# A change to a kernel

A Trainium2 kernel in raw Bass. Each change is traced through the code before it is run; then its result is given, and at the end why.

## The inputs

The reference program's inputs, by name, type and shape:

~~~text
x: float32 [8, 224, 512]
ctx_1024: float32 [8, 750, 512]
L0_attn_Wq: float32 [512, 512]
L0_attn_Wk: float32 [512, 512]
L0_attn_Wv: float32 [512, 512]
L0_attn_Wo: float32 [512, 512]
L0_attn_G1: float32 [512, 32]
L0_attn_G2: float32 [32, 512]
L0_attn_gamma: float32 [512]
L0_attn_beta: float32 [512]
L0_attn_theta: float32 [16, 1, 32]
L0_xattn_w_q: float32 [512, 512]
L0_xattn_w_kv: float32 [512, 1024]
L0_xattn_w_proj: float32 [512, 512]
L0_xattn_w_rel: float32 [1, 16]
L0_ffn_w_gate: float32 [2048, 512]
L0_ffn_w_up: float32 [2048, 512]
L0_ffn_w_down: float32 [512, 2048]
~~~

## The kernel

This version passes the check below. Parts that the changes do not touch are left out, as marked.

~~~python
import math
from contextlib import ExitStack
from dataclasses import dataclass
import concourse.bass as bass
from concourse import mybir
F32 = mybir.dt.float32
F32R = mybir.dt.float32r
BF16 = mybir.dt.bfloat16
I32 = mybir.dt.int32
ALU = mybir.AluOpType
ACT = mybir.ActivationFunctionType
AX = mybir.AxisListType
P = 128
D = 512
# ... lines 15 to 21 left out
DMA = 16
MAGIC = 12582912.0
# ... lines 24 to 28 left out
def wait_count(eng, sem, value):
    if not (isinstance(value, int) and value <= 0):
        eng.wait_ge(sem, value)
def wait_apart(eng, sem, value, passed):
    eng.wait_ge(sem, value)
    eng.sem_inc(passed, 1)
# ... lines 35 to 57 left out
def self_attention(nc, sems, x, Wq, Wk, Wv, Wo, G1, G2, gamma, beta, theta, x1, ffn_weights, w_tern, w_scales, shared, ahead):
# ... lines 59 to 68 left out
    TINY = 1e-5
    QMAX = 127.0
    ctx_rows, xa_weights, w_rel, k_rows, q_rows = (ahead[n] for n in ("context", "weights", "w_rel", "k_rows", "q_rows"))
    S = ctx_rows.shape[1]
# ... lines 73 to 76 left out
    with ExitStack() as ctx:
        sb = lambda name, shape, dt=F32: ctx.enter_context(nc.sbuf_tensor("sa_" + name, shape, dt))
        ps = lambda name, shape: ctx.enter_context(nc.psum_tensor("sa_" + name, shape, F32))
        sem = lambda name: sems.enter_context(nc.semaphore("sa_" + name))
# ... lines 81 to 85 left out
        cs = sb("cs", [P, 2, NG, N])
        x_raw = sb("x_raw", [T, NT, D])
        xn = sb("xn", [T, NT, D])
# ... lines 89 to 121 left out
        magic = shared["magic"]
# ... lines 123 to 127 left out
        bias = own(0, 4 * N).bitcast(F32R).rearrange("h (c n) -> h c n", c=4)
# ... lines 129 to 151 left out
        dve_passed, pool_passed = sem("dve_passed"), sem("pool_passed")
# ... lines 153 to 182 left out
        def sync(sp):
# ... lines 184 to 221 left out
            def store_rows():
                sp.wait_ge(bias_step, 6)
                for r in range(HG):
                    sp.dma_start(k_rows[r:r + 1, r], one_row).then_inc(rows_out, DMA)
                    for js in (slice(0, r), slice(r + 1, HG)):
# ... lines 227 to 232 left out
                sp.dma_start(q_rows[HG:2 * HG].rearrange("r h n -> h r n"), bias.bitcast(F32)).then_inc(rows_out, DMA)
# ... lines 234 to 263 left out
        def gpsimd(pool):
# ... lines 265 to 267 left out
            nc.gpsimd.memset(magic[:, 0:1], MAGIC).then_inc(const_made, 1)
            nc.gpsimd.memset(magic[:, 1:2], -MAGIC).then_inc(const_made, 1)
# ... lines 270 to 276 left out
            def rstd(b, mv, ve, rs, ready, veps, done, eps=EPS):
                wait_apart(pool, ready, NT * (b + 1), pool_passed)
                nc.gpsimd.tensor_scalar(ve[:], mv[:, :, 1], eps, None, ALU.add).then_inc(veps, 1)
                pool.wait_ge(veps, b + 1)
                nc.gpsimd.tensor_tensor(rs[:], ve[:], eps_half[:], ALU.pow).then_inc(done, 1)
            def add_beta(b):
                pool.wait_ge(res_in, DMA * (b + 1))
                pool.wait_ge(o_ready, NT * b)
                for t in range(NT):
                    add = nc.gpsimd.tensor_tensor(x_sum[:, t], x_res[:, t], beta_b[:], ALU.add)
                add.then_inc(beta_added, 1)
# ... lines 288 to 291 left out
            def clip_weights(unit):
# ... lines 293 to 297 left out
                nc.gpsimd.tensor_scalar(fw[r], fw[r], w_inv[:, n:n + 1], MAGIC, ALU.mult, ALU.add).then_inc(fw_clipped, 1)
                pool.wait_ge(fw_clipped, 2 * unit + 1)
                nc.gpsimd.tensor_scalar(fw[r], fw[r], MAGIC + 1.0, MAGIC - 1.0, ALU.min, ALU.max).then_inc(fw_clipped, 1)
            def split_gate_weights():
                pool.wait_ge(small_in, (1 + HG) * DMA)
                whole = HG - 1
                for i in range(2):
                    for k in range(KT):
                        wide = g1_raw[:, k].unsqueeze(1).broadcast_to([P, whole, HD])
                        nc.gpsimd.tensor_scalar(g1[:, i, k, 0:whole * HD].rearrange("p (r e) -> p r e", r=whole), wide, 1.0, None, ALU.mult)
                nc.gpsimd.memset(g1[:, 1, :, whole * HD:P].bitcast(F32), 0.0)
                nc.gpsimd.tensor_scalar(g2[:], g2_raw[:], 1.0, None, ALU.mult).then_inc(g_split, 1)
                pool.wait_ge(g_split, 1)
                nc.gpsimd.tensor_tensor(g1[:, 0, :, whole * HD:P], g1_raw[:], g1[:, 1, :, 0:HD].bitcast(F32),
                                        ALU.subtract).then_inc(g_split, 1)
# ... lines 313 to 330 left out
            for m, n in enumerate((1, 0)):
                pool.wait_ge(xw_hi, m + 1)
                nc.gpsimd.tensor_tensor(w_lo[:, n], xa_raw[:, n], w_hi[:, n].bitcast(F32), ALU.subtract).then_inc(xw_lo, 1)
# ... lines 334 to 336 left out
        def scalar(act):
# ... lines 338 to 340 left out
            def turn_x(half, b, u):
                filled(act, f"X{half}", u)
# ... lines 343 to 345 left out
                ks = slice(2 * half, 2 * half + 2)
                nc.scalar.activation(xT_hi[:, ks], bank[place[f"X{half}"]][:, 0:2 * N].rearrange("p (k n) -> p k n", k=2),
                                     ACT.Copy).then_inc(xT_hi_ready, 1)
            def silu(g, b, u):
                n = NG * b + g
                r = place[f"QK{g}"]
                filled(act, f"QK{g}", u)
                if not (isinstance(b, int) and b == 0 and g < 2):
                    act.wait_ge(rot_ready, n - 1)
                nc.scalar.activation(sq[:, g % 2], bank[r][:, 0:2 * N].rearrange("p (a n) -> p a n", a=2),
                                     ACT.Silu).then_inc(read[r], 1)
# ... lines 357 to 364 left out
            def split_o(half, b):
                act.wait_ge(attended, NG * b + 2 * half + 2)
                gs = slice(2 * half, 2 * half + 2)
                nc.scalar.activation(oT_hi[:, gs], psO[:, 0:2 * N].rearrange("p (g n) -> p g n", g=2),
                                     ACT.Copy).then_inc(oT_hi_ready, 1)
            def gate(b, u):
                for t in range(NT):
# ... lines 372 to 375 left out
                    nc.scalar.activation(sg[:, t], bank[r][0:T, :], ACT.Tanh, scale=0.5).then_inc(read[r], 1)
# ... lines 377 to 380 left out
            def finish_ternary(unit):
                act.wait_ge(fw_clipped, 2 * unit + 2)
                wait_count(act, tern_stored[unit % 2], DMA * (unit // 2))
                nc.scalar.activation(tern[unit % 2][:], fw[unit % RAWS], ACT.Identity, bias=magic[:, 1:2]).then_inc(tern_made, 1)
# ... lines 385 to 394 left out
            def project_next(b, u):
                for g in range(3):
                    silu(g, b + 1, u)
# ... lines 398 to 400 left out
                silu(3, b + 1, u)
# ... lines 402 to 422 left out
            silu(0, 0, u)
            silu(1, 0, u)
            split_weight(3)
            act.wait_ge(table_step, 10)
            nc.scalar.activation(cs[:], angle[:], ACT.Sin).then_inc(table_sin, 1)
            silu(2, 0, u)
            copy_v(0, 0, u)
            silu(3, 0, u)
# ... lines 431 to 440 left out
        def vector(dve):
# ... lines 442 to 450 left out
            def normalise(b):
                dve.wait_ge(x_meanvar, NT * (b + 1))
                dve.wait_ge(x_rstd, b + 1)
                for t in range(NT):
                    V.tensor_scalar(xn[:, t], x_raw[:, t], x_mv[:, t, 0:1], x_rs[:, t:t + 1], ALU.subtract,
                                    ALU.mult).then_inc(xn_ready, 1)
            def turn_x(half, b):
                dve.wait_ge(xT_hi_ready, 2 * b + half + 1)
                r = place[f"X{half}"]
                ks = slice(2 * half, 2 * half + 2)
                V.tensor_tensor(xT_lo[:, ks], bank[r][:, 0:2 * N].rearrange("p (k n) -> p k n", k=2),
                                xT_hi[:, ks].bitcast(F32), ALU.subtract).then_inc(read[r], 1)
            def rotate(g, b, u):
# ... lines 464 to 466 left out
                V.tensor_tensor(q_rot[:, g], sq[:, g % 2, 0].unsqueeze(1).broadcast_to([P, 2, N]), cs[:, :, g], ALU.mult)
                V.tensor_tensor(k_rot[:, g], sq[:, g % 2, 1].unsqueeze(1).broadcast_to([P, 2, N]), cs[:, :, g],
                                ALU.mult).then_inc(rot_ready, 1)
            def mask_energies(g, b):
# ... lines 471 to 473 left out
                V.tensor_tensor(et[:, g % 2], psE[0:T, :, 0:TRI], mask[:].unsqueeze(1).broadcast_to([T, HG, TRI]),
                                ALU.mult).then_inc(masked, 1)
            def split_o(half, b):
                dve.wait_ge(oT_hi_ready, 2 * b + half + 1)
                gs = slice(2 * half, 2 * half + 2)
                V.tensor_tensor(oT_lo[:, gs], psO[:, 0:2 * N].rearrange("p (g n) -> p g n", g=2),
                                oT_hi[:, gs].bitcast(F32), ALU.subtract).then_inc(oT_lo_ready, 1)
            def gate_output(t, b, u, gated):
# ... lines 482 to 485 left out
                V.scalar_tensor_tensor(out=y[:, t], in0=sg[:, t], scalar=1.0, in1=bank[r][0:T, :], op0=ALU.add,
                                       op1=ALU.mult).then_inc(read[r], 1)
# ... lines 488 to 491 left out
            def centre_output(b):
# ... lines 493 to 495 left out
                for t in range(NT):
                    dve.wait_ge(y_meanvar, NT * b + t + 1)
                    V.scalar_tensor_tensor(out=y[:, t], in0=y[:, t], scalar=y_mv[:, t, 0:1], in1=gamma_b[:],
                                           op0=ALU.subtract, op1=ALU.mult).then_inc(y_scaled, 1)
            def finish_output(b):
# ... lines 501 to 503 left out
                for t in range(NT):
                    dve.wait_ge(y_scaled, NT * b + t + 1)
                    V.scalar_tensor_tensor(out=o[:, t], in0=y[:, t], scalar=y_rs[:, t:t + 1], in1=x_sum[:, t],
                                           op0=ALU.mult, op1=ALU.add).then_inc(o_ready, 1)
            def split_t(b):
                dve.wait_ge(t4_hi_ready, b + 1)
                rows = slice(HD, 2 * HD)
                V.tensor_tensor(t4[rows, :], bank["A"][rows, 0:N], t4[rows, :].bitcast(F32), ALU.subtract).then_inc(read["A"], 1)
# ... lines 512 to 517 left out
            def make_angles():
# ... lines 519 to 521 left out
                for g in range(NG):
                    last = V.tensor_scalar(angle[:, 1, g], pos[:], theta_c[:, g:g + 1], None, ALU.mult)
                last.then_inc(table_step, 1)
            def make_turns():
                dve.wait_ge(table_step, 4)
                for c in range(2):
                    last = V.tensor_scalar(turns[:, c], angle[:, 1], 1 / two_pi, 0.25 if c == 0 else 0.0, ALU.mult, ALU.add)
                last.then_inc(table_step, 1)
            def round_turns():
                dve.wait_ge(table_step, 5)
                V.tensor_scalar(turns[:], turns[:], MAGIC, -MAGIC, ALU.add, ALU.add).then_inc(table_step, 1)
            def reduce_angles(n):
# ... lines 534 to 537 left out
                V.scalar_tensor_tensor(out=angle2, in0=turns2, scalar=-part, in1=before, op0=ALU.mult,
                                       op1=ALU.add).then_inc(table_step, 1)
            def clip_angles():
                dve.wait_ge(table_step, 9)
                LIMIT = 3.1415925
                V.tensor_scalar(angle[:, 0], angle[:, 0], math.pi / 2, LIMIT, ALU.add, ALU.min)
                V.tensor_scalar(angle[:, 1], angle[:, 1], -LIMIT, LIMIT, ALU.max, ALU.min).then_inc(table_step, 1)
            def split_weight(n):
                dve.wait_ge(w_split_hi, n + 1)
                V.tensor_tensor(w_lo[:, n], w_raw[:, n % 2], w_hi[:, n].bitcast(F32), ALU.subtract).then_inc(w_split_lo, 1)
            def split_gate_rows():
                dve.wait_ge(g_split, 1)
                rows = slice(2 * HD, 3 * HD)
                V.tensor_tensor(g2[rows, :], g2_raw[rows, :], g2[rows, :].bitcast(F32), ALU.subtract).then_inc(g_split, 1)
            def add_sums():
                dve.wait_ge(fw_summed, UNITS_W)
                V.tensor_reduce(w_abs, fw_sum[:].rearrange("p (n t) -> p n t", n=3), AX.X, ALU.add).then_inc(w_added, 1)
            def weight_scales(u):
                filled(dve, "S", u)
                V.tensor_scalar(w_mean, bank[place["S"]][:, 0:3], 1.0 / (PARTS_W * P * WC), TINY, ALU.mult,
                                ALU.max).then_inc(read[place["S"]], 1)
                taken(dve, "S", u)
                V.reciprocal(w_inv, w_mean).then_inc(w_scaled, 1)
                V.tensor_scalar(w_deq, w_mean, 1.0 / QMAX, None, ALU.mult).then_inc(w_scaled, 1)
# ... lines 562 to 599 left out
            def make_rows():
# ... lines 601 to 603 left out
                V.tensor_scalar(one_row, key_i, 0.0, 1.0, ALU.mult, ALU.add)
                V.tensor_scalar(zero_row, key_i, 0.0, None, ALU.mult)
                V.tensor_copy(xpos, xpos_i).then_inc(bias_step, 1)
                V.tensor_scalar(wr[:, 1:2], wr[:, 0:1], -1.0, None, ALU.mult).then_inc(bias_step, 1)
            def make_bias():
                dve.wait_ge(bias_step, 2)
                for c, (src, col) in enumerate(((ones[HD:HD + H, 0:1].broadcast_to([H, N]), 1), (xpos, 0))):
                    V.tensor_scalar(bias[:, 2 * c], src, wr[:, col:col + 1], None, ALU.mult).then_inc(bias_step, 1)
                for c, (src, col) in enumerate(((ones[HD:HD + H, 0:1].broadcast_to([H, N]), 1), (xpos, 0))):
                    dve.wait_ge(bias_step, 4)
                    V.scalar_tensor_tensor(out=bias[:, 2 * c + 1], in0=src, scalar=wr[:, col:col + 1], in1=bias[:, 2 * c].bitcast(F32),
                                           op0=ALU.mult, op1=ALU.subtract).then_inc(bias_step, 1)
# ... lines 616 to 651 left out
        def tensor(pe):
# ... lines 653 to 658 left out
            def transpose_x(half, b, u):
                pe.wait_ge(xn_ready, NT * (b + 1))
                out = free(f"X{half}", u)
                for k in (0, 1):
                    for t in range(NT):
                        c = k * N + t * T
                        last = M.transpose(out[:, c:c + T], xn[:, t, (2 * half + k) * P:(2 * half + k + 1) * P], ident[0:T, 0:T])
                done(last, f"X{half}")
# ... lines 667 to 689 left out
            def energies(g, b):
                pe.wait_ge(rot_ready, NG * b + g + 1)
                wait_count(pe, masked, NG * b + g)
                for t in range(NT):
                    cols = slice(0, N) if t == 0 else slice(N, TRI)
                    for c in range(2):
                        for j in range(HG):
                            own = slice(HD * j, HD * (j + 1))
# ... lines 698 to 700 left out
            def attend(g, b, v_uses):
# ... lines 702 to 708 left out
                for t in range(NT):
                    es = slice(0, N) if t == 0 else slice(N, TRI)
# ... lines 711 to 759 left out
                    M.matmul(psE[:, 0, 0:P], ones[:], ones[:], start=True, stop=True)
            pe.wait_ge(const_made, CONSTS)
            u = uses(0)
            pe.wait_ge(theta_in, DMA)
            M.transpose(psO[:, 0:NG], theta_rows, ident[0:NG, 0:NG]).then_inc(table_step, 1)
            keep_busy(18)
            transpose_x(0, 0, u)
            transpose_x(1, 0, u)
            keep_busy(7)
            for g in range(3):
                project_qk(g, 0, u)
            pe.wait_ge(w_split_lo, 3)
            project_v(0, 0, u)
            project_qk(3, 0, u)
            project_v(1, 0, u)
            pe.wait_ge(g_split, 3)
            project_t(0, u)
            iteration(0, uses(1), uses(0), first=True)
            pe.wait_ge(w_split_lo, 4)
            iteration(1, uses(2, 1), uses(1))
            for b in range(2, B - 1):
                iteration(b, uses(2, b), uses(2, b - 1))
            iteration(B - 1, uses(3), uses(2, B - 2), last=True)
            def last_output(t):
                project_o(t, B - 1, uses(4))
            def banks_read():
                taken(pe, "G1", uses(3))
                for t in range(NT):
                    taken(pe, f"Y{t}", uses(4))
            return last_output, banks_read
        return SelfAttention(sync, gpsimd, scalar, vector, tensor, masked, attended, o_ready, stored, tern_made, tern_stored, w_scaled,
                             ctx_in, xw_in, xw_lo)
def ternary_ffn(nc, sems, ctx, places, x2, x2_stored, inner, turned, w_deq, out):
    rows = x2.shape[0] * x2.shape[1]
    TILES = rows // P
    WHOLE = (rows - x2.shape[1]) // P
    I = inner
    CW = 512
    NC = I // CW
    IT = I // P
    HALF = IT // 2
    QMAX = 127.0
    TINY = 1e-5
    sb = lambda name, shape, dt=F32: ctx.enter_context(nc.sbuf_tensor("ff_" + name, shape, dt))
    sem = lambda name: sems.enter_context(nc.semaphore("ff_" + name))
    ident, magic, eps_half = places["ident"], places["magic"], places["eps_half"]
    take = lambda name, first, size, dt=F32: places[name][:, first:first + size].bitcast(dt) if dt != F32 else places[name][:, first:first + size]
    gu_T = [[half.rearrange("p (k i) -> p k i", k=KT) for half in turned[n]] for n in range(2)]
    down_T = [half.rearrange("p (k d) -> p k d", d=D) for half in turned[2]]
    x_raw = take("x", 0, D)
    x_st = sb("x_st", [P, 6])
    x_mv = sb("x_mv", [P, 2])
    x_ve = sb("x_ve", [P, 1])
    x_rs = sb("x_rs", [P, 1])
    xn = take("x", D, D)
    x_big = sb("x_big", [P, 1])
    x_amax = sb("x_amax", [P, 1])
    x_inv = sb("x_inv", [P, 1])
    x_scale = sb("x_scale", [P, 1])
    xm = take("x", 2 * D, D)
    xq = take("x", 3 * D, D // 2, BF16)
    xq_T = take("sums", 0, D // 2, BF16).rearrange("p (k c) -> p k c", k=KT)
    deq = sb("deq", [P, 3])
    gate = take("packed_q", 0, 2 * CW).rearrange("p (a c) -> p a c", a=2)
    h = take("packed_k", 0, I).rearrange("p (a c) -> p a c", a=NC)
    h_big = sb("h_big", [P, NC])
    h_max = sb("h_max", [P, 1])
    h_amax = sb("h_amax", [P, 1])
    h_inv = sb("h_inv", [P, 1])
    h_scale = sb("h_scale", [P, 1])
    hm = take("context", 0, I).rearrange("p (a c) -> p a c", a=NC)
    hq = take("context", I, I // 2, BF16).rearrange("p (a c) -> p a c", a=NC)
    hq_T = take("context", I + I // 2, I // 2, BF16).rearrange("p (k c) -> p k c", k=IT)
    x_res = take("context", 2 * I, D)
    y = take("context", 2 * I + D, D)
    psS, psM, psO, psR = places["banks"]
    spare, = (n for n in range(3) if n not in places["output_banks"])
    psG, psU = [psM[:, 0], psS[:, 0]], [psM[:, 1], psS[:, 1]]
    psX = psR[:, spare].bitcast(BF16)
    psT = [psR[:, n].bitcast(BF16) for n in places["output_banks"]]
# ... lines 840 to 852 stand in the diff
    x_rows = x2.rearrange("b n d -> (b n) d").rearrange("(i p) d -> i p d", p=P)
    out_rows = out.rearrange("b n d -> (b n) d").rearrange("(i p) d -> i p d", p=P)
    is_first = lambda i: isinstance(i, int) and i == 0
    LAST = TILES - 1
    is_last = lambda i: isinstance(i, int) and i == LAST
    def sync(sp):
        def load_x(i):
            if not is_first(i):
                sp.wait_ge(xn_ready, i)
            sp.dma_start(x_raw[:], x_rows[i]).then_inc(x_in, DMA)
        def load_residual(i):
            if not is_first(i):
                sp.wait_ge(y_ready, i)
            sp.dma_start(x_res[:], x_rows[i]).then_inc(res_in, DMA)
# ... lines 867 to 873 stand in the diff
                                       hq[:, cs].rearrange("p a c -> p (a c)")).then_inc(hq_turned[half], DMA)
        def first_x():
            sp.wait_ge(*places["x_read"])
            sp.wait_ge(x2_stored, 2 * DMA)
            load_x(0)
        def second_x():
            load_x(1)
        def rest():
            sp.wait_ge(x2_stored, (x2.shape[0] - 1) * DMA)
            sp.wait_ge(*places["context_read"])
            load_x(2)
            load_residual(0)
            for i in range(TILES - 1):
                if i + 3 == WHOLE:
# ... lines 888 to 896 stand in the diff
        def rstd(i):
            wait_apart(pool, x_meanvar, i + 1, pool_passed)
            nc.gpsimd.tensor_scalar(x_ve[:], x_mv[:, 1:2], EPS, None, ALU.add).then_inc(x_veps, 1)
            pool.wait_ge(x_veps, i + 1)
            nc.gpsimd.tensor_tensor(x_rs[:], x_ve[:], eps_half[:], ALU.pow).then_inc(x_rstd, 1)
        def normalise(i):
            if not is_first(i):
                pool.wait_ge(xm_ready, i)
            wait_apart(pool, x_rstd, i + 1, pool_passed)
            nc.gpsimd.tensor_scalar(xn[:], x_raw[:], x_mv[:, 0:1], x_rs[:], ALU.subtract, ALU.mult).then_inc(xn_ready, 1)
        def round_x(i):
            if not is_first(i):
                pool.wait_ge(xq_ready, i)
# ... lines 910 to 915 stand in the diff
        def normalised(i):
            rstd(i)
# ... lines 918 to 935 stand in the diff
        def copy_turned_x(i):
# ... lines 937 to 943 stand in the diff
                act.wait_ge(h_ready, NC * i + c - 1)
            nc.scalar.activation(gate[:, c % 2], psG[c % 2], ACT.Silu, scale=deq[:, 0:1]).then_inc(gate_ready, 1)
        def copy_turned_h(half):
            act.wait_ge(h_turned, half + 1)
            act.wait_ge(hq_T_ready, half)
            nc.scalar.activation(hq_T[:, half * HALF:(half + 1) * HALF].rearrange("p k c -> p (k c)"), psT[half],
                                 ACT.Copy).then_inc(hq_T_ready, 1)
        def round_hidden(i, half):
            act.wait_ge(h_scale_ready, i + 1)
            if is_first(i) or is_last(i):
# ... lines 954 to 977 stand in the diff
                copy_turned_x(i + 2)
        def program():
            for c in range(NC):
                silu(0, c)
            copy_turned_x(1)
            body(0, True)
            with act.Fori(1, TILES - 2) as i:
                body(i, True)
            body(TILES - 2, False)
            round_hidden(LAST, 1)
            copy_turned_h(1)
        return copy_turned_x, program
    def vector(dve):
        V = nc.vector
        def statistics(i):
            dve.wait_ge(x_in, DMA * (i + 1))
            V.bn_stats(x_st[:], x_raw[:]).then_inc(x_stats, 1)
            wait_apart(dve, x_stats, i + 1, dve_passed)
# ... lines 996 to 1019 stand in the diff
            V.tensor_scalar(deq[:, 0:2], w_deq[:, 0:2], x_amax[:], None, ALU.mult).then_inc(deq_ready, 1)
        def down_dequantiser(i):
            dve.wait_ge(h_amax_ready, i + 1)
            wait_count(dve, y_ready, i)
            V.tensor_scalar(deq[:, 2:3], w_deq[:, 2:3], h_amax[:], None, ALU.mult).then_inc(down_deq_ready, 1)
        def hidden(i, c):
# ... lines 1026 to 1031 stand in the diff
            if not is_first(i):
                dve.wait_ge(hm_ready, 2 * i - 2 + c // 2 + 1)
            V.scalar_tensor_tensor(out=h[:, c], in0=psU[c % 2], scalar=deq[:, 1:2], in1=gate[:, c % 2],
                                   op0=ALU.mult, op1=ALU.mult).then_inc(h_ready, 1)
        def largest_hidden(i, c):
            dve.wait_ge(h_ready, NC * i + c + 1)
            V.tensor_reduce(h_big[:, c:c + 1], h[:, c], AX.X, ALU.max, apply_absolute_value=True).then_inc(h_big_ready, 1)
# ... lines 1039 to 1045 stand in the diff
            dve.wait_ge(res_in, DMA * (i + 1))
            wait_count(dve, stored, DMA * i)
            V.scalar_tensor_tensor(out=y[:], in0=psY[:], scalar=deq[:, 2:3], in1=x_res[:], op0=ALU.mult,
                                   op1=ALU.add).then_inc(y_ready, 1)
        def round_first_half(i):
            dve.wait_ge(h_scale_ready, i + 1)
            cs = slice(0, NC // 2)
            V.tensor_scalar(hm[:, cs], h[:, cs], h_scale[:], MAGIC, ALU.mult, ALU.add).then_inc(hm_ready, 1)
        def finish_hidden(i, half):
# ... lines 1055 to 1061 stand in the diff
            V.tensor_copy(hq_T[:, 0:HALF].rearrange("p k c -> p (k c)"), psT[0]).then_inc(hq_T_ready, 1)
        def scaled(i):
# ... lines 1064 to 1076 stand in the diff
            if ahead:
                statistics(i + 3)
# ... lines 1079 to 1086 stand in the diff
            hidden(1, 2)
            round_x(2)
            statistics(3)
# ... lines 1090 to 1096 stand in the diff
            round_x(1)
            hidden(0, 2)
            statistics(2)
            hidden(0, 3)
            input_dequantisers(1)
            hidden_scale(0)
            round_first_half(0)
            multiply(1, 0)
        def rest(take_outputs):
            largest_hidden(1, 0)
            down_dequantiser(0)
            second_half_of_second_tile(take_outputs)
            with dve.Fori(1, TILES - 3) as i:
                body(i, True, True)
            body(TILES - 3, True, False)
            body(TILES - 2, False, False)
            round_first_half(LAST)
            add_residual(LAST - 1)
            down_dequantiser(LAST)
            for half in range(2):
                finish_hidden(LAST, half)
            copy_first_half(LAST)
            add_residual(LAST)
        return statistics, scaled, round_first, first_tile, rest
    def tensor(pe):
        M = nc.tensor
        def turn_x(i):
            if is_first(i):
                pe.wait_ge(*places["spare_read"])
            pe.wait_ge(xq_ready, i + 1)
            wait_count(pe, xq_T_ready, i)
            for k in range(KT):
                last = M.transpose(psX[:, k * P:(k + 1) * P], xq[:, k * P:(k + 1) * P], ident[:])
            last.then_inc(xq_turned, 1)
        def gate_up(i, c):
            if is_first(i) and c % 2 == 0:
                pe.wait_ge(*places["gate_up_placed"][c // 2])
            if c == 0:
                pe.wait_ge(xq_T_ready, i + 1)
            if not (is_first(i) and c < 2):
                pe.wait_ge(h_ready, NC * i + c - 1)
            for w, bank in enumerate((psG, psU)):
# ... lines 1139 to 1147 stand in the diff
            last.then_inc(h_turned, 1)
        def down(i, half):
            if is_first(i) and half == 0:
                pe.wait_ge(*places["down_placed"])
            if half == 0:
                wait_count(pe, y_ready, i)
            if is_last(i):
                pe.wait_ge(hq_T_ready, half + 1)
            else:
                pe.wait_ge(hq_turned[half], DMA * (i + 1))
            for m in range(HALF):
                k = half * HALF + m
                last = M.matmul(psY[:], hq_T[:, k], down_T[half][:, m], start=k == 0, stop=k == IT - 1)
            if half == 1:
                last.then_inc(y_full, 1)
        def body(i, prep, outputs=None):
            for c in range(NC):
                gate_up(i + 1, c)
            if outputs is not None:
                outputs()
            down(i, 0)
            if prep:
                turn_x(i + 2)
            down(i, 1)
        def rest(outputs):
            for c in range(1, NC):
                gate_up(0, c)
            turn_x(1)
            body(0, True, outputs)
            with pe.Fori(1, TILES - 2) as i:
                body(i, True)
            body(TILES - 2, False)
            for full_read, count in places["outputs_read"]:
                pe.wait_ge(full_read, count)
            for half in range(2):
                turn_hidden(TILES - 1, half)
            for half in range(2):
                down(TILES - 1, half)
        return turn_x, gate_up, rest
    return sync, gpsimd, scalar, vector, tensor
def cross_attention(nc, sems, sa, x1, ctx_rows, k_rows, q_rows, x2, shared, w_tern, w_deq, out):
    B, N, _ = x1.shape
    S = ctx_rows.shape[1]
    T = N // NT
    KB = 125
    NK = S // KB
    SEG = S // 2 + 1
    OVER = 2 * SEG - S
    NB = NK // 2
    C_FIRST = 2
    PARTS = 3 * HD
    ROW_SHIFT = PARTS
    ROW_BIAS = PARTS + HG
    ROWS = ROW_BIAS + 4
    SCALE = HD ** -0.5
    DEN = 256
    UNITS = NB * HG
    SUMS = NK - 1
    LAST_STEP = UNITS - HG
    HALVES = 2 * NT * HG
    BEATS = 16
    EXP_BANKS = 2
    PROJ_BANKS = 3
    counts = (2, 1, 1, 1, 1, 1, 1, 2, 2, 1, 2, 1)
    halves_at = [range(sum(counts[:k]), sum(counts[:k + 1])) for k in range(BEATS)]
    unit_at = [(k // HG, k % HG) if k < UNITS else None for k in range(BEATS)]
    attend_at = {5: 0, 9: 1, 13: 2}
    DENOMINATORS_AT = 2
    TURN_AT = 12
    last_counts = (3, 2, 0, 1, 1, 2, 1, 2, 2, 1, 1)
    last_halves_at = [range(sum(last_counts[:k]), sum(last_counts[:k + 1])) for k in range(BEATS)]
    LAST_SLOT = NG * B - 1
    SHORT = LAST_SLOT - 2
    PART_SUMS = 3
    halves_of = lambda n: last_halves_at if n > SHORT else halves_at
    sums_of = lambda n: SUMS if n < NG * (B - 1) else PART_SUMS if n <= SHORT else 0
    summed_before = lambda n: sum(sums_of(m) for m in range(n))
    I = w_tern[0].shape[0]
    PIECES = 4
    parts_of = {"V": 3, "K": 3, "Y": 3, "q": 1, "r": 1, "X": 1}
# ... lines 1228 to 1275 left out
    with ExitStack() as ctx:
        sb = lambda name, shape, dt=F32: ctx.enter_context(nc.sbuf_tensor("xa_" + name, shape, dt))
        ps = lambda name, shape: ctx.enter_context(nc.psum_tensor("xa_" + name, shape, F32))
        sem = lambda name: sems.enter_context(nc.semaphore("xa_" + name))
        ident, ones, magic, w_hi, w_lo, space = (shared[n] for n in ("ident", "ones", "magic", "w_hi", "w_lo", "space"))
# ... lines 1281 to 1289 left out
        xn_all = sb("xn", [P, NT, D])
        xn = xn_all[0:T]
# ... lines 1292 to 1325 left out
        dve_passed, pool_passed, sp_passed = sem("dve_passed"), sem("pool_passed"), sem("sp_passed")
# ... lines 1327 to 1347 left out
        ffn_places = {"ident": ident_b, "magic": magic, "eps_half": ffn_eps, "sums": sum_space,
# ... lines 1349 to 1353 left out
                      "passed": (dve_passed, pool_passed),
# ... lines 1355 to 1362 left out
        def _(sp):
            def load_x(b):
# ... lines 1365 to 1368 left out
                sp.dma_start(xn[:], x1_rows[b]).then_inc(x_in, DMA)
# ... lines 1370 to 1385 left out
            def pack_queries(b, pair):
# ... lines 1387 to 1390 left out
                gs = slice(2 * pair, 2 * pair + 2)
# ... lines 1392 to 1459 left out
        def _(pool):
            def clear_shift(b, s):
                wait_apart(pool, st_full, UNITS * (NG * b + s + 1), pool_passed)
                nc.gpsimd.memset(q4[ROW_SHIFT:ROW_SHIFT + HG, s].bitcast(F32), 0.0).then_inc(shift_cleared, 1)
                pool.wait_ge(shift_cleared, NG * b + s + 1)
            def rstd(b):
                wait_apart(pool, x_meanvar, NT * (b + 1), pool_passed)
                nc.gpsimd.tensor_scalar(x_ve[:], x_mv[:, :, 1], EPS, None, ALU.add).then_inc(x_veps, 1)
# ... lines 1468 to 1470 left out
            def split_heads(b, s):
                n = NG * b + s
                if s == 0 and b >= 1:
                    for what in ("Y0", "Y1"):
                        wait_apart(pool, full[bank_of[what, b - 1]], use_of[what, b - 1], pool_passed)
                wait_apart(pool, o_ready, n + 1, pool_passed)
                nc.gpsimd.tensor_scalar(oT_hi[:, s], o_f[:], 1.0, None, ALU.mult).then_inc(oT_hi_ready, 1)
                pool.wait_ge(oT_hi_ready, n + 1)
                nc.gpsimd.tensor_tensor(oT_lo[:, s], o_f[:], oT_hi[:, s].bitcast(F32), ALU.subtract).then_inc(oT_ready, 1)
                pool.wait_ge(oT_ready, n + 1)
            def sum_keys(b, s):
                n = NG * b + s
                wait_count(pool, den_full, n)
                for m in range(sums_of(n)):
                    i, a = divmod(m + 1, 2)
                    tile = pT[:, (s + i) % 2, :, a * N:(a + 1) * N]
                    if m in (0, 1, 3):
                        wait_apart(pool, exp_done, UNITS * n + HG * (i + 1), pool_passed)
# ... lines 1489 to 1491 left out
                    nc.gpsimd.tensor_tensor(p_sum[:], before, tile, ALU.add).then_inc(p_summed, 1)
# ... lines 1493 to 1501 left out
            def load_context(b, piece):
# ... lines 1503 to 1506 left out
                tiles = (slice(0, C_FIRST), slice(C_FIRST, NK))[piece]
                pool.dma_start(cv[:, b % 2, tiles],
                               ctx_rows[b].rearrange("(a p) d -> p a d", p=KB)[:, tiles]).then_inc(c_in, DMA)
            def store(b):
                for what in ("Y0", "Y1"):
                    pool.wait_ge(read[bank_of[what, b]], use_of[what, b])
                pool.dma_start(x2_rows[b], x_res[:]).then_inc(stored, DMA)
# ... lines 1514 to 1528 left out
            nc.gpsimd.tensor_tensor(w_lo[:, 3], w_raw[:, 1], w_hi[:, 3].bitcast(F32), ALU.subtract).then_inc(w_split_lo, 1)
            rstd(1)
            load_context(1, 1)
            for b in range(B):
                for s in range(NG):
                    if (b, s) != (0, 0):
                        split_heads(*((b, s - 1) if s > 0 else (b - 1, NG - 1)))
                    if s == 1 and b >= 1:
                        store(b - 1)
# ... lines 1538 to 1556 left out
            ffn_rest(lambda: store(B - 1))
        @block.scalar
        def _(act):
            def copy(out, in_, scale=1.0):
                return nc.scalar.activation(out, in_, ACT.Copy, scale=scale)
# ... lines 1562 to 1564 left out
            def take(what, b):
# ... lines 1566 to 1580 left out
                elif what[0] == "X":
# ... lines 1582 to 1630 left out
        def _(dve):
            V = nc.vector
            def statistics(b):
                dve.wait_ge(x_in, DMA * (b + 1))
                for t in range(NT):
                    V.bn_stats(x_st[:, t], xn[:, t]).then_inc(x_stats, 1)
# ... lines 1637 to 1639 left out
            def normalise(b):
                dve.wait_ge(x_meanvar, NT * (b + 1))
                dve.wait_ge(x_rstd, b + 1)
                for t in range(NT):
                    V.tensor_scalar(xn[:, t], xn[:, t], x_mv[:, t, 0:1], x_rs[:, t:t + 1], ALU.subtract,
                                    ALU.mult).then_inc(xn_ready, 1)
            def take(what, b):
# ... lines 1647 to 1650 left out
                if what[0] == "Y":
# ... lines 1652 to 1654 left out
                    V.tensor_tensor(x_res[:, t], src[0:T, :], x_res[:, t], ALU.add).then_inc(read[r], 1)
                    return
                dve.wait_ge(high[r], high_of[what, b])
                if what[0] == "K":
                    seg = "ab".index(what[2])
                    cols = slice(seg * SEG, (seg + 1) * SEG)
                    src, hi, lo = src[:, 0:SEG], k_st[:, 0, cols], k_st[:, 1, cols]
                elif what[0] == "r":
                    cols = slice(int(what[1]) * KB, (int(what[1]) + 1) * KB)
                    src, hi, lo = src[:, 0:KT * KB].rearrange("p (k n) -> p k n", k=KT), cT_hi[:, :, cols], cT_lo[:, :, cols]
                elif what[0] == "X":
                    seg = "ab".index(what[1])
                    ks = slice(2 * seg, 2 * seg + 2)
                    src, hi, lo = src[:, 0:2 * N].rearrange("p (k n) -> p k n", k=2), xT_hi[:, ks], xT_lo[:, ks]
                else:
                    g = int(what[1])
                    V.scalar_tensor_tensor(out=q_st[:, g, 1], in0=src[:, 0:N], scalar=SCALE, in1=q_st[:, g, 0].bitcast(F32),
                                           op0=ALU.mult, op1=ALU.subtract).then_inc(read[r], 1)
                    return
                V.tensor_tensor(lo, src, hi.bitcast(F32), ALU.subtract).then_inc(read[r], 1)
            def reduce_half(n, half):
# ... lines 1676 to 1681 left out
                V.tensor_reduce(m_part[:, t, jj, seg:seg + 1], psM[0:T, seg, 0:SEG], AX.X, ALU.max).then_inc(mx_read, 1)
            def join_maxima(n):
                dve.wait_ge(mx_read, HALVES * (n + 1))
                V.tensor_reduce(m_neg[:], m_part[:], AX.X, ALU.max, negate=True).then_inc(maxima_ready, 1)
            def divide(b, s):
# ... lines 1687 to 1691 left out
                V.reciprocal(den[:], psO[:, DEN:DEN + N]).then_inc(den_ready, 1)
                dve.wait_ge(den_ready, n + 1)
                wait_count(dve, oT_ready, n)
                V.tensor_tensor(o_f[:], psO[:, 0:N], den[:], ALU.mult).then_inc(o_ready, 1)
            def split_weight(n):
                dve.wait_ge(w_split_hi, n - 1)
                V.tensor_tensor(w_lo[:, n], w_raw[:, n % 2], w_hi[:, n].bitcast(F32), ALU.subtract).then_inc(w_split_lo, 1)
# ... lines 1699 to 1756 left out
        def _(pe):
            M = nc.tensor
            def do(what, b, part):
# ... lines 1760 to 1783 left out
                elif what[0] == "X":
# ... lines 1785 to 1787 left out
                    for k in (0, 1):
                        for t in range(NT):
                            last = M.transpose(out[:, k * N + t * T:k * N + (t + 1) * T],
                                               xn[:, t, (2 * seg + k) * P:(2 * seg + k + 1) * P], ident[0:T, 0:T])
# ... lines 1792 to 1931 left out
def decoder_layer(nc, x, context, Wq, Wk, Wv, Wo, G1, G2, gamma, beta, theta, w_q, w_kv, w_proj, w_rel,
# ... lines 1933 to 1935 left out
    with ExitStack() as sems:
        w_scales = [sems.enter_context(nc.sbuf_tensor("w_" + n, [P, 3], F32))[:] for n in ("abs", "mean", "inv", "deq")]
# ... lines 1938 to 1942 left out
        with ExitStack() as both:
            sb = lambda name, shape, dt=F32: both.enter_context(nc.sbuf_tensor(name, shape, dt))
            with ExitStack() as over:
                w_hi, w_lo = (over.enter_context(nc.sbuf_tensor(n, [P, 4, KT, D], F32R)) for n in ("w_hi", "w_lo"))
            w_all = sb("w_all", [P, 2, 4, KT * D])
            shared = {"ident": sb("ident", [P, P]), "ones": sb("ones", [P, P]), "magic": sb("magic", [P, 2]), "w_hi": w_hi, "w_lo": w_lo, "w_all": w_all, "space": sb("space", [P, 2 * KT * D]),
# ... lines 1949 to 1973 left out
~~~

## The check

Each version is built for the chip and then run in the instruction-level simulator with its race detector on. The run must end, and the outputs must be finite and agree with the reference within bounds. A version can fail by a data race, a semaphore race, a deadlock, NaN or inf, wrong values, a read of memory that it has not written, or a refusal by the build. The simulator fills memory that was never written with NaN and refuses most reads of bytes that still belong to an earlier tile. The race detector takes semaphore waits and drains, with what follows from them, as order. Queue order serves between TensorE's matmuls and transposes, except in the row-tile case below; on another engine it does not order a compute instruction's write after an earlier compute instruction's read, whatever the distance. It also counts as data races, when nothing orders them, two engines on one PSUM bank and 32-partition quadrant, reads included; two matmuls from different row tiles of one tiling mode into one bank and quadrant; and two Pool instructions in which different Q7 cores both read or both write the same 16 partitions, the cores being counted from each operand's start partition. A wait on an engine's compute instruction covers its earlier compute instructions. Most reads of SBUF or PSUM bytes last written under another tensor's name are refused, padding included.

## Change 1, to the kernel above

~~~diff
--- before.py
+++ after.py
@@ -840,13 +840,14 @@
     psY = psO
     x_in, res_in, stored = sem("x_in"), sem("res_in"), sem("stored")
     x_stats, x_meanvar, x_veps, x_rstd, xn_ready = (sem(n) for n in ("x_stats", "x_meanvar", "x_veps", "x_rstd", "xn_ready"))
-    x_big_ready, x_amax_ready, x_inv_ready, x_scale_ready, xm_ready, xq_ready = (
-        sem(n) for n in ("x_big_ready", "x_amax_ready", "x_inv_ready", "x_scale_ready", "xm_ready", "xq_ready"))
+    x_step, x_amax_ready, x_scale_ready, xm_ready, xq_ready = (
+        sem(n) for n in ("x_step", "x_amax_ready", "x_scale_ready", "xm_ready", "xq_ready"))
     xq_turned, xq_T_ready = sem("xq_turned"), sem("xq_T_ready")
     deq_ready, gu_full, gate_ready, h_ready = sem("deq_ready"), sem("gu_full"), sem("gate_ready"), sem("h_ready")
     h_big_ready, h_max_ready, h_amax_ready, h_inv_ready, h_scale_ready = (
         sem(n) for n in ("h_big_ready", "h_max_ready", "h_amax_ready", "h_inv_ready", "h_scale_ready"))
-    hm_ready, hq_ready, h_turned, hq_T_ready = sem("hm_ready"), sem("hq_ready"), sem("h_turned"), sem("hq_T_ready")
+    hm_ready, h_turned, hq_T_ready = sem("hm_ready"), sem("h_turned"), sem("hq_T_ready")
+    hq_ready = [sem("hq_ready0"), sem("hq_ready1")]
     hq_turned = [sem("hq_turned0"), sem("hq_turned1")]
     down_deq_ready, y_full, y_ready = sem("down_deq_ready"), sem("y_full"), sem("y_ready")
     dve_passed, pool_passed = places["passed"]
@@ -867,7 +868,7 @@
         def turn_hidden(i):
             for half in range(2):
                 cs = slice(half * NC // 2, (half + 1) * NC // 2)
-                sp.wait_ge(hq_ready, 2 * i + half + 1)
+                sp.wait_ge(hq_ready[half], i + 1)
                 if half == 0:
                     wait_count(sp, y_full, i)
                 sp.dma_start_transpose(hq_T[:, half * HALF:(half + 1) * HALF],
@@ -888,9 +889,9 @@
                     sp.wait_ge(x2_stored, x2.shape[0] * DMA)
                 if i + 3 < TILES:
                     load_x(i + 3)
+                turn_hidden(i)
                 if i > 0:
                     load_residual(i)
-                turn_hidden(i)
             load_residual(TILES - 1)
         return first_x, second_x, rest
     def gpsimd(pool):
@@ -910,6 +911,11 @@
             wait_apart(pool, x_scale_ready, i + 1, pool_passed)
             nc.gpsimd.tensor_scalar(xm[:], xn[:], x_scale[:], MAGIC, ALU.mult, ALU.add).then_inc(xm_ready, 1)
             pool.wait_ge(xm_ready, i + 1)
+        def finish_first_half(i):
+            pool.wait_ge(hm_ready, 2 * i + 1)
+            wait_count(pool, hq_turned[0], DMA * i)
+            cs = slice(0, NC // 2)
+            nc.gpsimd.tensor_scalar(hq[:, cs], hm[:, cs], -MAGIC, 1.0, ALU.add, ALU.mult).then_inc(hq_ready[0], 1)
         def store(i):
             pool.wait_ge(y_ready, i + 1)
             pool.dma_start(out_rows[i], y[:]).then_inc(stored, DMA)
@@ -918,18 +924,21 @@
             normalise(i)
         def rest(store_outputs):
             normalised(2)
+            finish_first_half(0)
             round_x(2)
             normalised(3)
             store_outputs()
-            store(0)
             with pool.Fori(1, TILES - 3) as i:
+                finish_first_half(i)
                 round_x(i + 2)
+                store(i - 1)
                 normalised(i + 3)
+            finish_first_half(TILES - 3)
+            round_x(LAST)
+            store(TILES - 4)
+            finish_first_half(TILES - 2)
+            for i in range(TILES - 3, TILES):
                 store(i)
-            round_x(LAST)
-            store(TILES - 3)
-            store(TILES - 2)
-            store(TILES - 1)
             pool.wait_ge(stored, TILES * DMA)
         return normalised, round_x, rest
     def scalar(act):
@@ -937,7 +946,7 @@
             act.wait_ge(xq_turned, i + 1)
             nc.scalar.activation(xq_T[:].rearrange("p k c -> p (k c)"), psX[:, 0:KT * P], ACT.Copy).then_inc(xq_T_ready, 1)
         def silu(i, c):
-            act.wait_ge(gu_full, NC * i + c + 1)
+            act.wait_ge(gu_full, 2 * (NC * i + c) + 1)
             if c == 0:
                 act.wait_ge(deq_ready, i + 1)
             if not (is_first(i) and c < 2):
@@ -954,24 +963,18 @@
                 act.wait_ge(hm_ready, 2 * i + half)
             cs = slice(half * NC // 2, (half + 1) * NC // 2)
             nc.scalar.activation(hm[:, cs], h[:, cs], ACT.Identity, bias=magic[:, 0:1], scale=h_scale[:]).then_inc(hm_ready, 1)
-        def finish_hidden(i, half):
-            act.wait_ge(hm_ready, 2 * i + half + 1)
-            wait_count(act, hq_turned[half], DMA * i)
-            cs = slice(half * NC // 2, (half + 1) * NC // 2)
-            nc.scalar.activation(hq[:, cs], hm[:, cs], ACT.Identity, bias=magic[:, 1:2]).then_inc(hq_ready, 1)
+        def finish_second_half(i):
+            act.wait_ge(hm_ready, 2 * i + 2)
+            wait_count(act, hq_turned[1], DMA * i)
+            cs = slice(NC // 2, NC)
+            nc.scalar.activation(hq[:, cs], hm[:, cs], ACT.Identity, bias=magic[:, 1:2]).then_inc(hq_ready[1], 1)
         def body(i, prep):
-            if is_first(i):
-                silu(i + 1, 0)
-                round_hidden(i, 1)
-                silu(i + 1, 1)
-                finish_hidden(i, 0)
-            else:
+            if not is_first(i):
                 round_hidden(i, 0)
-                round_hidden(i, 1)
-                silu(i + 1, 0)
-                finish_hidden(i, 0)
-                silu(i + 1, 1)
-            finish_hidden(i, 1)
+            silu(i + 1, 0)
+            round_hidden(i, 1)
+            silu(i + 1, 1)
+            finish_second_half(i)
             silu(i + 1, 2)
             silu(i + 1, 3)
             if prep:
@@ -996,24 +999,18 @@
             V.bn_aggr(x_mv[:], x_st[:]).then_inc(x_meanvar, 1)
         def largest_x(i):
             dve.wait_ge(xn_ready, i + 1)
-            V.tensor_reduce(x_big[:], xn[:], AX.X, ALU.max, apply_absolute_value=True).then_inc(x_big_ready, 1)
-        def scale_of(i, big, amax, inv, scale, big_ready, amax_ready, inv_ready, scale_ready):
-            dve.wait_ge(big_ready, i + 1)
-            V.tensor_scalar(amax, big, TINY, None, ALU.max).then_inc(amax_ready, 1)
-            dve.wait_ge(amax_ready, i + 1)
-            V.reciprocal(inv, amax).then_inc(inv_ready, 1)
-            dve.wait_ge(inv_ready, i + 1)
-            V.tensor_scalar(scale, inv, QMAX, None, ALU.mult).then_inc(scale_ready, 1)
+            V.tensor_reduce(x_big[:], xn[:], AX.X, ALU.max, apply_absolute_value=True).then_inc(x_step, 1)
         def scale_x(i):
-            scale_of(i, x_big[:], x_amax[:], x_inv[:], x_scale[:], x_big_ready, x_amax_ready, x_inv_ready, x_scale_ready)
+            dve.wait_ge(x_step, 2 * i + 1)
+            V.tensor_scalar(x_amax[:], x_big[:], TINY, None, ALU.max).then_inc(x_amax_ready, 1)
+            dve.wait_ge(x_amax_ready, i + 1)
+            V.reciprocal(x_inv[:], x_amax[:]).then_inc(x_step, 1)
+            dve.wait_ge(x_step, 2 * i + 2)
+            V.tensor_scalar(x_scale[:], x_inv[:], QMAX, None, ALU.mult).then_inc(x_scale_ready, 1)
         def round_x(i):
             dve.wait_ge(xm_ready, i + 1)
             wait_count(dve, xq_turned, i)
             V.tensor_scalar(xq[:], xm[:], MAGIC, QMAX, ALU.subtract, ALU.min).then_inc(xq_ready, 1)
-        def dequantisers(i):
-            input_dequantisers(i)
-            if not is_first(i):
-                down_dequantiser(i - 1)
         def input_dequantisers(i):
             dve.wait_ge(x_amax_ready, i + 1)
             wait_count(dve, gate_ready, NC * i)
@@ -1026,6 +1023,7 @@
             multiply(i, c)
             largest_hidden(i, c)
         def multiply(i, c):
+            dve.wait_ge(gu_full, 2 * (NC * i + c) + 2)
             dve.wait_ge(gate_ready, NC * i + c + 1)
             if c == 0:
                 dve.wait_ge(deq_ready, i + 1)
@@ -1039,7 +1037,12 @@
         def hidden_scale(i):
             dve.wait_ge(h_big_ready, NC * (i + 1))
             V.tensor_reduce(h_max[:], h_big[:], AX.X, ALU.max).then_inc(h_max_ready, 1)
-            scale_of(i, h_max[:], h_amax[:], h_inv[:], h_scale[:], h_max_ready, h_amax_ready, h_inv_ready, h_scale_ready)
+            dve.wait_ge(h_max_ready, i + 1)
+            V.tensor_scalar(h_amax[:], h_max[:], TINY, None, ALU.max).then_inc(h_amax_ready, 1)
+            dve.wait_ge(h_amax_ready, i + 1)
+            V.reciprocal(h_inv[:], h_amax[:]).then_inc(h_inv_ready, 1)
+            dve.wait_ge(h_inv_ready, i + 1)
+            V.tensor_scalar(h_scale[:], h_inv[:], QMAX, None, ALU.mult).then_inc(h_scale_ready, 1)
         def add_residual(i):
             dve.wait_ge(down_deq_ready, i + 1)
             dve.wait_ge(y_full, i + 1)
@@ -1055,7 +1058,7 @@
             dve.wait_ge(hm_ready, 2 * i + 2)
             dve.wait_ge(hq_turned[half], DMA * i)
             cs = slice(half * NC // 2, (half + 1) * NC // 2)
-            V.tensor_scalar(hq[:, cs], hm[:, cs], MAGIC, QMAX, ALU.subtract, ALU.min).then_inc(hq_ready, 1)
+            V.tensor_scalar(hq[:, cs], hm[:, cs], MAGIC, QMAX, ALU.subtract, ALU.min).then_inc(hq_ready[half], 1)
         def copy_first_half(i):
             dve.wait_ge(h_turned, 1)
             dve.wait_ge(y_full, i)
@@ -1064,13 +1067,15 @@
             largest_x(i)
             scale_x(i)
         def round_first():
-            dequantisers(0)
+            input_dequantisers(0)
             round_x(0)
         def body(i, prep, ahead):
-            dequantisers(i + 1)
+            input_dequantisers(i + 1)
             if prep:
                 scaled(i + 2)
             hidden(i + 1, 0)
+            add_residual(i - 1)
+            down_dequantiser(i)
             hidden(i + 1, 1)
             if prep:
                 round_x(i + 2)
@@ -1079,8 +1084,6 @@
             hidden(i + 1, 2)
             hidden(i + 1, 3)
             hidden_scale(i + 1)
-            if prep:
-                add_residual(i)
         def second_half_of_second_tile(take_outputs):
             hidden(1, 1)
             scaled(2)
@@ -1090,7 +1093,6 @@
             hidden(1, 3)
             hidden_scale(1)
             take_outputs()
-            add_residual(0)
         def first_tile():
             hidden(0, 0)
             hidden(0, 1)
@@ -1139,9 +1141,9 @@
                 for k in range(KT):
                     last = M.matmul(bank[c % 2], xq_T[:, k], gu_T[w][c // 2][:, k, c % 2 * CW:(c % 2 + 1) * CW],
                                     start=k == 0, stop=k == KT - 1)
-            last.then_inc(gu_full, 1)
+                last.then_inc(gu_full, 1)
         def turn_hidden(i, half):
-            pe.wait_ge(hq_ready, 2 * i + half + 1)
+            pe.wait_ge(hq_ready[half], i + 1)
             for m in range(HALF):
                 k = half * HALF + m
                 last = M.transpose(psT[half][:, m * P:(m + 1) * P], hq[:, k * P // CW, k * P % CW:k * P % CW + P], ident[:])
~~~

### Trace

1. Diff, hunk by hunk.
   - Declarations: `x_big_ready` and `x_inv_ready` become `x_step`; `hq_ready` becomes two semaphores.
   - SP: `turn_hidden` waits on `hq_ready[half]`; `load_residual(i)` moves behind `turn_hidden(i)`.
   - Pool: new `finish_first_half` reads `hm[:, 0:NC//2]` and writes `hq`; stores are moved.
   - ACT: `silu` waits at `2 * (NC * i + c) + 1`; the first-half finish is gone; `body` is reordered.
   - DVE: `scale_of` is split; `multiply` waits on `gu_full`; `add_residual(i-1)` and `down_dequantiser(i)` sit after `hidden(i+1, 0)`.
   - PE: `gu_full` is raised twice per c; `turn_hidden` waits on `hq_ready[half]`.

2. `x_step`. `largest_x(0)` gives 1 and the wait is 1. The reciprocal gives 2 and the wait is 2. Tile 1 gives 3 and 4. Both increments are on DVE, and each is waited for before the next. The count identifies one instruction, so the merge is sound.

3. `gu_full`. For tile i, c, n = NC*i + c. The gate matmul group gives 2n+1 and the up group gives 2n+2. `silu` waits 2n+1 and reads `psG[c % 2]`; `multiply` waits 2n+2 and reads `psU[c % 2]`. The two are `psM[:, 0]`/`psM[:, 1]` or `psS[:, 0]`/`psS[:, 1]`. With the 512-column fp32 outputs, each is a full bank, so ACT reading one while PE fills the other is no bank conflict. PE's rewrite waits `h_ready >= NC*i + c - 1`, which follows the multiply of c-2, and that multiply waited for both the gate and the up result. This closes.

4. `hq_ready` counts. Pool calls `finish_first_half` for 0, then 1 to TILES-4 in the loop, then TILES-3 and TILES-2, which is TILES-1 increments. DVE adds the last in `finish_hidden(LAST, 0)`. Could DVE's increment be unordered with Pool's? It waits `hq_turned[0] >= DMA*LAST`, and SP's transpose of TILES-2 waited for `hq_ready[0] >= TILES-1`. It is ordered. Half 1 has TILES-1 increments from ACT and one from DVE, ordered the same way.

5. Deadlock question. In SP trip i, `turn_hidden(i)` needs Pool's finish of i, which needs `hm_ready >= 2i+1`. For i=1 this is ACT `round_hidden(1, 0)`, needing `hidden_scale(1)`, issued before DVE `body(1)`. `load_residual(1)` then needs `y_ready >= 1`, from `add_residual(0)` in DVE `body(1)`; its residual was loaded before the SP loop, and its `y_full` comes from PE `body(0)`. In Pool trip j, `store(j-1)` needs `add_residual(j-1)` in DVE `body(j)`, before DVE needs `round_x(j+2)`, which Pool has already issued. At the end, `add_residual(TILES-3)` needs `stored >= DMA*(TILES-3)`, so `store(TILES-4)`, which needs only `add_residual(TILES-4)` from the preceding body. No cycle appears.

6. Values and operands of the new Pool instruction. `hm` and `hq` are SBUF, so Pool may touch them. `(hm - MAGIC) * 1.0` into bf16 matches the former ACT Identity with the bias of -MAGIC. `hm_ready >= 2i+1` covers the first-half write, and `hq_turned[0] >= DMA*i` covers the previous transpose's read of `hq`. This closes.

7. Who protects Pool's read of `hm` from the next write? Formerly ACT itself read `hm[:, first half]`, and its later `silu` increments carried that order. For a middle tile, ACT `round_hidden(i, 0)` waits only `h_scale_ready >= i+1`. That comes from DVE `hidden_scale(i)` in `body(i-1)`, after `round_x(i+1)`, which waits `xm_ready >= i+2`. Pool issues `round_x(i+1)` in trip i-1, directly after `finish_first_half(i-1)`. A wait on an engine's compute instruction covers its earlier compute instructions, so the read is ordered. For i=1, DVE's `round_x(2)` waits for Pool's `round_x(2)`, which follows `finish_first_half(0)`. This closes for i up to TILES-2.

8. The last tile is different. DVE `body(TILES-2, False, False)` has `prep` false, so neither `scaled` nor `round_x` runs. Next comes `round_first_half(LAST)`, with one wait, `h_scale_ready >= LAST+1`, raised by DVE itself. It writes `hm[:, 0:NC//2]`. Pool's `finish_first_half(TILES-2)` reads those bytes. Does any wait join them?

9. Candidate paths.
   - `add_residual(TILES-3)` waits `stored >= DMA*(TILES-3)`, the last of these being `store(TILES-4)`. Pool issues that just before `finish_first_half(TILES-2)`, so it does not cover it.
   - Its `y_full >= TILES-2` comes from `down(TILES-3, 1)`, needing only transposes of TILES-3.
   - Its residual load is in SP trip TILES-3, before `turn_hidden(TILES-2)`.
   - `multiply(LAST, c)` waits on `gu_full`, `gate_ready`, `deq_ready` and `hm_ready >= 2*LAST - 2 + c//2 + 1`. The `hm_ready` increments are from ACT's rounding, not Pool's finish. PE issues `gate_up(LAST, c)` before `down(TILES-2, 0)`.
   - ACT's `silu(LAST, c)` may follow `finish_second_half(TILES-2)`, which waits `hq_turned[1] >= DMA*(TILES-2)`, that is, transposes through TILES-3.
   - `xq_T_ready >= LAST+1` goes back to Pool `round_x(LAST)`, which also precedes the finish.
   - `add_residual(LAST-1)`, whose `y_full` would cover the finish through `hq_turned`, stands after `round_first_half(LAST)`.

   No path remains. Pool's read at TILES-2 and DVE's write at LAST are unordered.

10. Other moved DVE work. `down_dequantiser(i)` writes `deq[:, 2:3]` after `add_residual(i-1)` and waits `y_ready >= i`. The later rewrite of `h_amax` lies behind the `h_ready` wait for `hidden(i+1, 1)`, which covers the earlier read. SP's `load_residual(i)` still waits for the reader of `x_res`. These close.

11. Weighing. Counts, values and progress hold. The one fault is the write-after-read on the first half of `hm` at the last tile, across Pool and DVE. It depends on no particular timing, since the detector judges by waits and the printed waits leave the pair open. The forecast is a data race.

Verdict before the run: it fails with a data race (chance of passing: 6 in 100).

### Result

The version failed with a data race.

~~~text
RaceCondition: Single-core race (core 0)
WRITE(xa_c_space) without proper synchronization with prior op READ(xa_c_space) which is Pool instruction #499, but this WRITE is only synchronized with Pool instructions through #497.
Prior Instruction I-2697 :  PL TensorScalarPtr wait:S[ff_hq_turned0]>=192 out=[dt.bfloat16@xa_c_space_set+4096:[[12000, 128], [1, 1024]]] in=[dt.float32@xa_c_space_set:[[6000, 128], [1, 1024]], -12582912, 1] op0=AluOpType.add reverse0=False op1=AluOpType.mult reverse1=False apply_transpose=False is_tensor_scalar_addr=False is_scalar_tensor_tensor=False is_tensor_tensor_scan=False negate_second_output=False  update:S[ff_hq_ready0]++1
Current Instruction I-7620 : DVE TensorScalarPtr wait:S[ff_h_scale_ready]>=14 out=[dt.float32@xa_c_space_set:[[6000, 128], [1, 1024]]] in=[dt.float32@xa_k4_space_set:[[6016, 128], [1, 1024]], dt.float32@ff_h_scale_set:[[1, 128], [1, 1]], 12582912] op0=AluOpType.mult reverse0=False op1=AluOpType.add reverse1=False apply_transpose=False is_tensor_scalar_addr=False is_scalar_tensor_tensor=False is_tensor_tensor_scan=False negate_second_output=False  update:S[ff_hm_ready]++1
~~~

## Trying a fix

Steps 8 and 9 found it. Pool #499, waiting `hq_turned0` >= 192 = 16 * 12, is `finish_first_half(12)`; the DVE write, waiting `h_scale_ready` >= 14, is `round_first_half(13)`. Only `hq_ready[0]` >= 13 names that Pool read, so the writer must wait for it.

~~~diff
--- before.py
+++ after.py
@@ -1052,4 +1052,5 @@
                                    op1=ALU.add).then_inc(y_ready, 1)
         def round_first_half(i):
+            wait_count(dve, hq_ready[0], i)
             dve.wait_ge(h_scale_ready, i + 1)
             cs = slice(0, NC // 2)
~~~

Pool raises `hq_ready[0]` for tiles 0 to 12, so count 13 covers its last read of `hm`; tile 0 waits for nothing. The next increment is DVE's own, behind the wait, so no semaphore race. Pool's finish needs ACT's rounding, transposes through tile 11 and `store(10)`, all independent of this DVE point, so no deadlock. The remaining risk is a tail fault that the early stop hid; the printed waits show none. Chance of passing: 92 in 100.

The patched version passed the check.

The pass confirms that the added wait closes the reported pair and that no further fault shows; the patched version was not run on a chip. The patch cures the fault and gives up the overlap of DVE's tile 13 rounding with Pool's finish of tile 12. That the writer "must wait for it" is too strict: `hq_turned[0]` >= 208 would also cover that read, though later. Step 7 covers the middle tiles.

## Why change 1 failed

The deciding rule is in the check: only waits, drains and what follows from them order two engines. In the passing kernel ACT issued `finish_hidden(12, 0)` before `silu(13, 1)`, so DVE's `gate_ready` wait in `multiply(13, 1)` covered the read of `hm`. The Trainium skill's architecture overview also calls unsynchronised access by independent engines a real hazard, so a chip could finish tile 12 from tile 13's values. How often the timing would allow it was not measured.

The trace in hindsight. The forecast before the run was right, and by the real cause. Steps 8 and 9 decided it, and they hold: the last body runs no `round_x`, and no candidate path reaches Pool's read. With TILES = 14 their figures recount: for `add_residual(11)`, `y_full` >= 12 and `stored` >= 176, and for `multiply(13, c)`, `hm_ready` >= 26 at most.

Step 3 took the bank layout from 512 fp32 columns; the PSUM declarations are left out. The patched version's pass bears out steps 2 to 5 in the simulator only.

To carry over. When a read of a reused buffer moves to another engine, check every later writer of it, the specially handled last tile above all, for a wait that reaches the new reader. Waits that covered it by way of prefetch work vanish where that work is switched off.
